# A change to a kernel

A Trainium2 kernel in raw Bass for eight cores. Each change is traced through the code before it is run; then its result is given, and at the end why.

## The inputs

From the reference program:

~~~python
kernel_name = 'mk_seq_postln_d1_jaxref_1024_a2efdd'
def setup_inputs(seed: int = 0):
    np.random.seed(seed)
    _w = jnp.asarray
    def _L0_attn_setup():
        import jax, jax.numpy as jnp
        import numpy as np
        B, T, D, H = (64, 512, 1024, 1024)
        key = jax.random.key(seed)
        k1, k2, k3 = jax.random.split(key, 3)
        scale = 0.02
        return {'x': jax.random.normal(k1, (B, T, D), dtype=jnp.float32), 'Wi': jax.random.normal(k2, (H, D), dtype=jnp.float32) * scale, 'bi': jnp.zeros((H,), dtype=jnp.float32), 'Wh': jax.random.normal(k3, (H, H), dtype=jnp.float32) * scale, 'bh': jnp.zeros((H,), dtype=jnp.float32)}
    _L0_attn_in = _L0_attn_setup()
    def _L0_ffn_setup():
        import jax, jax.numpy as jnp
        import numpy as np
        TOP_K = 4
        N_GROUP = 4
        TOPK_GROUP = 2
        ROUTED_SCALING = 1.0
        def _route(x_flat, gate_weight, e_bias):
            T = x_flat.shape[0]
            E = gate_weight.shape[0]
            logits = jnp.einsum('th,eh->te', x_flat, gate_weight)
            scores = jax.nn.sigmoid(logits)
            scores_for_choice = scores + e_bias[None, :]
            grp = scores_for_choice.reshape(T, N_GROUP, E // N_GROUP)
            top2, _ = jax.lax.top_k(grp, 2)
            group_scores = top2.sum(axis=-1)
            _, group_idx = jax.lax.top_k(group_scores, TOPK_GROUP)
            group_mask = jax.nn.one_hot(group_idx, N_GROUP, dtype=scores.dtype).sum(axis=1)
            score_mask = jnp.repeat(group_mask, E // N_GROUP, axis=1)
            tmp_scores = jnp.where(score_mask > 0, scores_for_choice, 0.0)
            _, topk_idx = jax.lax.top_k(tmp_scores, TOP_K)
            topk_weight = jnp.take_along_axis(scores, topk_idx, axis=1)
            denom = topk_weight.sum(axis=-1, keepdims=True) + 1e-20
            topk_weight = topk_weight / denom * ROUTED_SCALING
            return (topk_idx, topk_weight)
        key = jax.random.key(seed)
        k1, k2, k3, k4, k5 = jax.random.split(key, 5)
        B, S, H, I, E = (1, 2048, 1024, 512, 16)
        hidden_states = jax.random.normal(k1, (B, S, H), dtype=jnp.float32)
        gate_weight = jax.random.normal(k2, (E, H), dtype=jnp.float32) * (1.0 / np.sqrt(H))
        e_bias = jnp.zeros((E,), dtype=jnp.float32)
        gate_proj = jax.random.normal(k3, (E, I, H), dtype=jnp.float32) * 0.02
        up_proj = jax.random.normal(k4, (E, I, H), dtype=jnp.float32) * 0.02
        down_proj = jax.random.normal(k5, (E, H, I), dtype=jnp.float32) * 0.02
        return {'hidden_states': hidden_states, 'gate_weight': gate_weight, 'e_bias': e_bias, 'gate_proj': gate_proj, 'up_proj': up_proj, 'down_proj': down_proj}
    _L0_ffn_in = _L0_ffn_setup()
    _d = {
        "L0_attn_x": _L0_attn_in["x"],
        "L0_attn_Wi": _L0_attn_in["Wi"],
        "L0_attn_bi": _L0_attn_in["bi"],
        "L0_attn_Wh": _L0_attn_in["Wh"],
        "L0_attn_bh": _L0_attn_in["bh"],
        "L0_ffn_gate_weight": _L0_ffn_in["gate_weight"],
        "L0_ffn_e_bias": _L0_ffn_in["e_bias"],
        "L0_ffn_gate_proj": _L0_ffn_in["gate_proj"],
        "L0_ffn_up_proj": _L0_ffn_in["up_proj"],
        "L0_ffn_down_proj": _L0_ffn_in["down_proj"],
    }
    _x0 = _d["L0_attn_x"]
    _d["L0_attn_x"] = jax.random.normal(jax.random.fold_in(jax.random.key(seed), 1), (8, 2048, 1024), dtype=_x0.dtype)
    del _x0
    return _d
~~~

## The kernel

This version passes the check below.

~~~python
import numpy as np
from contextlib import ExitStack
import concourse.bass as bass
import concourse.mybir as mybir
from concourse.bass_utils import run_bass_kernel_spmd
F32 = mybir.dt.float32
F16 = mybir.dt.float16
AF = mybir.ActivationFunctionType
OP = mybir.AluOpType
AX = mybir.AxisListType
D = 1024
T = 2048
NE = 16
II = 512
KC = D // 128
BIG = 65536.0
NT = 256
NTILE = T // NT
NSUB = T // 128
HR = 512
NP = 24
NS = 3
PSZ = 8192
FEAT = np.arange(D).reshape(4, 8, 32).transpose(1, 0, 2).reshape(D)
class Lane:
    def __init__(self, gen):
        self.gen = gen
        self.due = next(gen, None)
    def go(self, now):
        if self.due is None or self.due > now:
            return False
        self.due = next(self.gen, None)
        return True
def build_nc():
    nc = bass.Bass("TRN2", target_bir_lowering=False)
    x_fm = nc.dram_tensor("x_fm", [D, T], F32, kind="ExternalInput")
    wiT = nc.dram_tensor("wiT", [D, D], F32, kind="ExternalInput")
    whT = nc.dram_tensor("whT", [D, D], F32, kind="ExternalInput")
    b_in = nc.dram_tensor("b_in", [2, D], F32, kind="ExternalInput")
    gwT = nc.dram_tensor("gwT", [D, NE], F32, kind="ExternalInput")
    ebias = nc.dram_tensor("ebias", [1, NE], F32, kind="ExternalInput")
    moe_w = nc.dram_tensor("moe_w", [NP, 128, PSZ], F32, kind="ExternalInput")
    ident = nc.dram_tensor("ident", [128, 128], F16, kind="ExternalInput")
    invD_in = nc.dram_tensor("invD_in", [128, 128], F16, kind="ExternalInput")
    cidx_in = nc.dram_tensor("cidx_in", [128, 36], F32, kind="ExternalInput")
    w16 = nc.dram_tensor("w16", [NP, 128, PSZ], F16, kind="Internal")
    outT = nc.dram_tensor("outT", [D, T], F32, kind="ExternalOutput")
    es = ExitStack()
    with es:
        def sb(name, shape, dt):
            return es.enter_context(nc.sbuf_tensor(name, shape, dt))
        def psum(name):
            return es.enter_context(nc.psum_tensor(name, [128, 512], F32))
        def sem(name):
            return es.enter_context(nc.semaphore(name))
        id_sb = sb("id_sb", [128, 128], F16)
        invD_sb = sb("invD_sb", [128, 128], F16)
        cidx = sb("cidx", [128, 36], F32)
        eb_bc = sb("eb_bc", [128, NE], F32)
        gwT16 = sb("gwT16", [128, KC * NE], F16)
        bi_bc = sb("bi_bc", [128, 256], F32)
        bh_bc = sb("bh_bc", [128, 256], F32)
        warm = sb("warm", [128, 1], F32)
        mhalf = sb("mhalf", [128, 1], F32)
        wiT16 = sb("wiT16", [128, KC * D], F16)
        whT16 = sb("whT16", [128, KC * D], F16)
        x16 = [sb(f"x16_{i}", [128, KC * NT], F16) for i in range(2)]
        xi = [sb(f"xi{i}", [128, 256], F16) for i in range(2)]
        hist = sb("hist", [128, KC * HR], F16)
        h0 = sb("h0", [128, KC], F16)
        zt = [sb(f"zt{i}", [128, 128], F32) for i in range(2)]
        ru = [sb(f"ru{i}", [128, KC * NT], F32) for i in range(3)]
        u16 = [sb(f"u16_{i}", [128, KC * NT], F16) for i in range(2)]
        r16s = sb("r16s", [128, KC * 128], F16)
        r2s = sb("r2s", [128, KC * 128], F16)
        st_sb = sb("st_sb", [128, 256], F32)
        m2_sb = sb("m2_sb", [128, 128], F32)
        rs_sb = sb("rs_sb", [128, 128], F32)
        r16b = sb("r16b", [128, KC * NT], F16)
        r2b = sb("r2b", [128, KC * NT], F16)
        st2_sb = sb("st2_sb", [128, 512], F32)
        m22_sb = sb("m22_sb", [128, 256], F32)
        rs2_sb = sb("rs2_sb", [128, 256], F32)
        th_sb = sb("th_sb", [128, NE], F32)
        sc_sb = sb("sc_sb", [128, NE], F32)
        R = [sb(f"rtR{i}", [128, 16], F32) for i in range(4)]
        G = [sb(f"rtG{i}", [128, 4], F32) for i in range(3)]
        H = [sb(f"rtH{i}", [128, 1], F32) for i in range(2)]
        comb16 = sb("comb16", [128, NE], F16)
        wbc = [sb(f"wbc{i}", [128, NE * NT], F16) for i in range(2)]
        s1 = [sb(f"s1_{i}", [128, NT], F32) for i in range(4)]
        s1w = [sb(f"s1w{i}", [128, NT], F32) for i in range(4)]
        act16 = sb("act16", [128, 64 * NT], F16)
        wsl = [sb(f"wsl{i}", [128, PSZ], F16) for i in range(NS)]
        zp = [psum(f"z{i}") for i in range(2)]
        xps = psum("xps")
        mps = psum("mps")
        pp = [psum(f"pp{i}") for i in range(4)]
        s_cst, s_wi, s_wh, s_gw, s_bias = sem("cst"), sem("wi"), sem("wh"), sem("gw"), sem("bias")
        s_x16 = [sem(f"x16l{i}") for i in range(2)]
        s_xl = [sem(f"xl{i}") for i in range(2)]
        s_cast = [sem(f"cast{i}") for i in range(NP)]
        s_wl = [sem(f"wl{i}") for i in range(NS)]
        s_h0, s_z, s_ta, s_tb, s_ha, s_hb = sem("h0r"), sem("z"), sem("ta"), sem("tb"), sem("ha"), sem("hb")
        s_xp, s_xi = sem("xp"), sem("xi")
        s_m, s_mev = sem("m"), sem("mev")
        s_pr, s_r2 = sem("pr"), sem("r2")
        s_vc, s_rs, s_sub, s_un, s_u16, s_cb = sem("vc"), sem("rs"), sem("sub"), sem("un"), sem("u16r"), sem("cb")
        s_gu, s_sl, s_sw, s_act, s_dn, s_y = sem("gu"), sem("sl"), sem("sw"), sem("act"), sem("dn"), sem("y")
        s_var, s_var2 = sem("var"), sem("var2")
        s_p2, s_rs2, s_sub2, s_o, s_out = sem("p2"), sem("rs2"), sem("sub2"), sem("o"), sem("out")
        def cols(t, cc, n, lo, w, width):
            return bass.AP(t, cc * width + lo, [[t.shape[1], 128], [width, n], [1, w]])
        def rep(t, n, lo, w):
            return bass.AP(t, lo, [[t.shape[1], 128], [0, n], [1, w]])
        def h_chunk(t, b):
            if t == 0:
                return bass.AP(h0, b, [[KC, 128], [0, 32]])
            return bass.AP(hist, b * HR + (t - 1) % HR, [[KC * HR, 128], [0, 32]])
        unit_at, dn_at, st_at, lg_at, wb_at, ln2_at = {}, {}, {}, {}, {}, {}
        m_of = {}
        span = {}
        with nc.Block() as blk:
            @blk.tensor
            def _(te):
                def xi_mm(n, kc):
                    j = n // 8
                    for g in range(4):
                        mi = te.matmul(out=xps[32 * g:32 * g + 32, 0:256],
                                       lhsT=x16[j % 2][:, kc * NT + 32 * (n % 8): kc * NT + 32 * (n % 8) + 32],
                                       rhs=wiT16[:, kc * D + 256 * g: kc * D + 256 * (g + 1)],
                                       start=(kc == 0), stop=(kc == KC - 1),
                                       tile_position=(0, 32 * g), skip_group_check=True)
                        if kc == 0 and g == 0 and n > 0:
                            mi._wait_ge(s_xi, n)
                    if kc == KC - 1:
                        mi.then_inc(s_xp, 1)
                def inject(t):
                    for g in range(4):
                        mi = te.matmul(out=zp[t % 2][32 * g:32 * g + 32, 0:256],
                                       lhsT=bass.AP(id_sb, 32 * g + t % 32, [[128, 128], [0, 32]]),
                                       rhs=xi[(t // 32) % 2][:, :],
                                       start=True, stop=False, tile_position=(0, 32 * g),
                                       skip_group_check=True)
                        if t % 32 == 0 and g == 0:
                            mi._wait_ge(s_xi, t // 32 + 1)
                now = 0
                def moe():
                    for k in range(NTILE):
                        for q in range(64):
                            e, ic = divmod(q, 4)
                            n = NP * k + e
                            for half in range(2):
                                for kc in range(KC):
                                    yield (NT * (k + 1) + L_TILE if q == 0 and half == 0 and kc == 0 else 0)
                                    if half == 0 and kc == 0:
                                        if q == 0:
                                            te.wait_ge(s_u16, 4 * (k + 1))
                                        if ic == 0:
                                            te.wait_ge(s_wl[n % NS], 16 * (n // NS + 1))
                                    mi = te.matmul(out=pp[q % 4][:, NT * half:NT * (half + 1)],
                                                   lhsT=wsl[n % NS][:, 4096 * half + II * kc + 128 * ic:
                                                                    4096 * half + II * kc + 128 * (ic + 1)],
                                                   rhs=u16[k % 2][:, NT * kc:NT * (kc + 1)],
                                                   start=(kc == 0), stop=(kc == KC - 1), skip_group_check=True)
                                    if half == 0 and kc == 0:
                                        if q >= 4:
                                            mi._wait_ge(s_act, 64 * k + q - 3)
                                        elif k > 0:
                                            mi._wait_ge(s_y, 8 * (k - 1) + 5 + q)
                            mi.then_inc(s_gu, 1)
                            unit_at[k, q] = now
                        for h in range(KC):
                            n = NP * k + 16 + h
                            for i in range(64):
                                yield 0
                                if i == 0:
                                    te.wait_ge(s_wl[n % NS], 16 * (n // NS + 1))
                                mi = te.matmul(out=pp[h % 4][:, 0:NT], lhsT=wsl[n % NS][:, 128 * i:128 * (i + 1)],
                                               rhs=act16[:, NT * i:NT * (i + 1)],
                                               start=(i == 0), stop=(i == 63), skip_group_check=True)
                                if h == 0 and i == 0:
                                    mi._wait_ge(s_act, 64 * k + 61)
                                elif h == 0 and i >= 61:
                                    mi._wait_ge(s_act, 64 * k + i + 1)
                                elif h >= 4 and i == 0:
                                    mi._wait_ge(s_y, 8 * k + h - 3)
                                elif h >= 1 and i == 0:
                                    mi._wait_ge(s_act, 64 * k + 61 + h)
                            mi.then_inc(s_dn, 1)
                            dn_at[k, h] = now
                def small():
                    m = 0
                    for k in range(NTILE):
                        for half in range(2):
                            j = 2 * k + half
                            s0 = 128 * (j + 1)
                            for kc in range(KC):
                                for src, lo in ((r16s, 0), (r2s, 128)):
                                    yield s0 + L_ST
                                    if kc == 0 and lo == 0:
                                        te.wait_ge(s_r2, j + 1)
                                    mi = te.matmul(out=mps[:, lo:lo + 128], lhsT=invD_sb[:, :],
                                                   rhs=src[:, 128 * kc:128 * (kc + 1)],
                                                   start=(kc == 0 and lo == 0), stop=(kc == KC - 1),
                                                   skip_group_check=True)
                                    if kc == 0 and lo == 0 and m > 0:
                                        mi._wait_ge(s_mev, m)
                            mi.then_inc(s_m, 1)
                            m_of["st", j] = m
                            m += 1
                            st_at[j] = now
                            for kc in range(KC):
                                yield s0 + L_LG
                                if kc == 0:
                                    te.wait_ge(s_u16, 2 * (j + 1))
                                mi = te.matmul(out=mps[:, 0:NE],
                                               lhsT=u16[k % 2][:, NT * kc + 128 * half: NT * kc + 128 * (half + 1)],
                                               rhs=gwT16[:, NE * kc:NE * (kc + 1)],
                                               start=(kc == 0), stop=(kc == KC - 1), skip_group_check=True)
                                if kc == 0:
                                    mi._wait_ge(s_mev, m)
                            mi.then_inc(s_m, 1)
                            m_of["lg", j] = m
                            m += 1
                            lg_at[j] = now
                            for w in range(4):
                                for i in range(4):
                                    yield s0 + L_WB + 2 * w
                                    if w == 0 and i == 0:
                                        te.wait_ge(s_cb, j + 1)
                                    mi = te.matmul(out=mps[:, 128 * i:128 * (i + 1)],
                                                   lhsT=bass.AP(comb16, 4 * w + i, [[NE, 128], [0, 128]]),
                                                   rhs=id_sb[:, :], start=True, stop=True, skip_group_check=True)
                                    if i == 0:
                                        mi._wait_ge(s_mev, m)
                                mi.then_inc(s_m, 1)
                                m_of["wb", j, w] = m
                                m += 1
                                wb_at[j, w] = now
                        if k > 0:
                            yield from ln2(k - 1, m, NT * (k + 1) + L_TILE + L_LN2)
                            m += 1
                    yield from ln2(NTILE - 1, m, 10 ** 6)
                def ln2(k, m, due):
                    for kc in range(KC):
                        for src, lo in ((r16b, 0), (r2b, NT)):
                            yield due
                            assert (k, KC - 1) in dn_at
                            if kc == 0 and lo == 0:
                                te.wait_ge(s_mev, m)
                            mi = te.matmul(out=mps[:, lo:lo + NT], lhsT=invD_sb[:, :],
                                           rhs=src[:, NT * kc:NT * (kc + 1)],
                                           start=(kc == 0 and lo == 0), stop=(kc == KC - 1), skip_group_check=True)
                            if lo == 0:
                                mi._wait_ge(s_p2, 8 * k + kc + 1)
                    mi.then_inc(s_m, 1)
                    m_of["st2", k] = m
                    ln2_at[k] = now
                te.wait_ge(s_cst, 16 * 12)
                te.wait_ge(s_wi, 16)
                for kc in range(KC):
                    if kc == 0:
                        te.wait_ge(s_x16[0], 16)
                    xi_mm(0, kc)
                te.wait_ge(s_wh, 16)
                te.wait_ge(s_gw, 16)
                te.wait_ge(s_h0, 1)
                inject(0)
                main, side = Lane(moe()), Lane(small())
                room = 0.0
                while now < T or main.due is not None or side.due is not None:
                    if now < T:
                        t = now
                        for b in range(KC):
                            for g in range(4):
                                mi = te.matmul(out=zp[t % 2][32 * g:32 * g + 32, 0:256],
                                               lhsT=h_chunk(t, b),
                                               rhs=whT16[:, b * D + 256 * g: b * D + 256 * (g + 1)],
                                               start=False, stop=(b == KC - 1), tile_position=(0, 32 * g),
                                               skip_group_check=True)
                                if t > 0 and b == 0 and g == 0:
                                    mi._wait_ge(s_ha, t)
                                if t > 0 and b == 4 and g == 0:
                                    mi._wait_ge(s_hb, t)
                        mi.then_inc(s_z, 1)
                        if t + 1 < T:
                            inject(t + 1)
                        n = t // 32 + 1
                        if n < T // 32 and 8 <= t % 32 < 16:
                            if n % 8 == 0 and t % 32 == 8:
                                te.wait_ge(s_x16[(n // 8) % 2], 16 * (n // 16 + 1))
                            xi_mm(n, t % 32 - 8)
                    room += FILL if now < T else FILL_END
                    while room > 0:
                        if side.go(now):
                            room -= 0.5
                        elif main.go(now):
                            room -= 1.0
                        else:
                            room = 0.0
                    if main.due is None and side.due == 10 ** 6:
                        while side.due is not None:
                            side.go(10 ** 6)
                    now += 1
                span["steps"] = now
            @blk.scalar
            def _(sc):
                def silu():
                    for k in range(NTILE):
                        for q in range(64):
                            yield unit_at[k, q] + 1
                            sc.activation(out=s1[q % 4][:, :], in_=pp[q % 4][:, 0:NT],
                                          func=AF.Silu)._wait_ge(s_gu, 64 * k + q + 1).then_inc(s_sl, 1)
                def evac():
                    for k in range(NTILE):
                        for half in range(2):
                            j = 2 * k + half
                            yield st_at[j] + 1
                            sc.activation(out=st_sb[:, :], in_=mps[:, 0:256], func=AF.Copy
                                          )._wait_ge(s_m, m_of["st", j] + 1).then_inc(s_mev, 1)
                            for p in range(2):
                                yield lg_at[j] - 4 + 2 * p
                                sc.activation(out=cols(u16[k % 2], 4 * p, 4, 128 * half, 128, NT),
                                              in_=cols(ru[k % 3], 4 * p, 4, 128 * half, 128, NT),
                                              func=AF.Copy)._wait_ge(s_un, 2 * j + p + 1).then_inc(s_u16, 1)
                            yield lg_at[j] + 1
                            sc.activation(out=th_sb[:, :], in_=mps[:, 0:NE], func=AF.Tanh, scale=0.5
                                          )._wait_ge(s_m, m_of["lg", j] + 1).then_inc(s_mev, 1)
                            for w in range(4):
                                yield wb_at[j, w] + 1
                                sc.activation(out=cols(wbc[k % 2], 4 * w, 4, 128 * half, 128, NT),
                                              in_=mps[:, :].rearrange("p (e t) -> p e t", e=4),
                                              func=AF.Copy)._wait_ge(s_m, m_of["wb", j, w] + 1).then_inc(s_mev, 1)
                        if k > 0:
                            yield from evac2(k - 1)
                    yield from evac2(NTILE - 1)
                def evac2(k):
                    yield ln2_at[k] + 1
                    sc.activation(out=st2_sb[:, :], in_=mps[:, :], func=AF.Copy
                                  )._wait_ge(s_m, m_of["st2", k] + 1).then_inc(s_mev, 1)
                sc.activation(out=warm[:, :], in_=warm[:, :], func=AF.Silu)._wait_ge(s_h0, 1)
                main, side = Lane(silu()), Lane(evac())
                now = 0
                while now < T or main.due is not None or side.due is not None:
                    if now < T:
                        t = now
                        sc.activation(out=bass.AP(hist, t % HR, [[KC * HR, 128], [HR, 4]]),
                                      in_=bass.AP(zt[0], 0, [[128, 128], [32, 4]]),
                                      func=AF.Tanh)._wait_ge(s_ta, t + 1).then_inc(s_ha, 1)
                        sc.activation(out=bass.AP(hist, 4 * HR + t % HR, [[KC * HR, 128], [HR, 4]]),
                                      in_=bass.AP(zt[1], 0, [[128, 128], [32, 4]]),
                                      func=AF.Tanh)._wait_ge(s_tb, t + 1).then_inc(s_hb, 1)
                        main.go(now) or side.go(now)
                    else:
                        main.go(now)
                        side.go(now)
                    now += 1
            @blk.vector
            def _(v):
                vc = 0
                def xi_out():
                    for n in range(1, T // 32):
                        yield 32 * (n - 1) + 17
                        v.tensor_tensor(out=xi[n % 2][:, :], in0=xps[:, 0:256], in1=bi_bc[:, :],
                                        op=OP.add)._wait_ge(s_xp, n + 1).then_inc(s_xi, 1)
                def moe():
                    for k in range(NTILE):
                        for q in range(64):
                            yield unit_at[k, q] + 2
                            v.tensor_tensor(out=act16[:, NT * q:NT * (q + 1)], in0=pp[q % 4][:, NT:2 * NT],
                                            in1=s1w[q % 4][:, :], op=OP.mult
                                            )._wait_ge(s_sw, 64 * k + q + 1).then_inc(s_act, 1)
                        for h in range(KC):
                            yield dn_at[k, h] + 1
                            v.tensor_tensor(out=ru[k % 3][:, NT * h:NT * (h + 1)], in0=pp[h % 4][:, 0:NT],
                                            in1=ru[k % 3][:, NT * h:NT * (h + 1)], op=OP.add
                                            )._wait_ge(s_dn, 8 * k + h + 1).then_inc(s_y, 1)
                def ln1():
                    for k in range(NTILE):
                        for half in range(2):
                            j = 2 * k + half
                            yield st_at[j] + 2
                            v.tensor_tensor(out=m2_sb[:, :], in0=st_sb[:, 0:128], in1=st_sb[:, 0:128], op=OP.mult
                                            )._wait_ge(s_mev, m_of["st", j] + 1).then_inc(s_vc, 1)
                            tick()
                            v.scalar_tensor_tensor(out=m2_sb[:, :], in0=st_sb[:, 128:256], scalar=1e-5, in1=m2_sb[:, :],
                                                   op0=OP.add, op1=OP.subtract
                                            )._wait_ge(s_vc, vc).then_inc(s_var, 1)
                            for p in range(2):
                                yield 0
                                a = cols(ru[k % 3], 4 * p, 4, 128 * half, 128, NT)
                                v.tensor_tensor(out=a, in0=a, in1=rep(st_sb, 4, 0, 128),
                                                op=OP.subtract).then_inc(s_sub, 1)
                            for p in range(2):
                                yield 0
                                a = cols(ru[k % 3], 4 * p, 4, 128 * half, 128, NT)
                                if p == 0:
                                    v.wait_ge(s_rs, j + 1)
                                v.tensor_tensor(out=a, in0=a, in1=rep(rs_sb, 4, 0, 128),
                                                op=OP.mult)._wait_ge(s_sub, 2 * j + p + 1).then_inc(s_un, 1)
                            yield lg_at[j] + 2
                            yield from route(j)
                def tick():
                    nonlocal vc
                    vc += 1
                def route(j):
                    def done(i):
                        i._wait_ge(s_vc, vc).then_inc(s_vc, 1)
                        tick()
                    cj, cg, ce = cidx[:, 0:16], cidx[:, 16:20], cidx[:, 20:36]
                    by4 = lambda t: bass.AP(t, 0, [[16, 128], [4, 4], [1, 4]])
                    spread = lambda t: bass.AP(t, 0, [[4, 128], [1, 4], [0, 4]])
                    tt, ts, stt, red = v.tensor_tensor, v.tensor_scalar, v.scalar_tensor_tensor, v.tensor_reduce
                    v.wait_ge(s_mev, m_of["lg", j] + 1)
                    done(ts(out=sc_sb[:, :], in0=th_sb[:, :], scalar1=0.5, scalar2=0.5, op0=OP.mult, op1=OP.add))
                    done(tt(out=R[0][:, :], in0=sc_sb[:, :], in1=eb_bc[:, :], op=OP.add))
                    done(red(out=G[0][:, :], in_=by4(R[0]), axis=AX.X, op=OP.max))
                    done(tt(out=by4(R[1]), in0=by4(R[0]), in1=spread(G[0]), op=OP.is_equal))
                    yield 0
                    done(tt(out=R[1][:, :], in0=R[1][:, :], in1=cj, op=OP.mult))
                    done(red(out=G[1][:, :], in_=by4(R[1]), axis=AX.X, op=OP.min))
                    done(tt(out=by4(R[1]), in0=cj.rearrange("p (g i) -> p g i", g=4), in1=spread(G[1]), op=OP.is_equal))
                    done(stt(out=R[1][:, :], in0=R[1][:, :], scalar=-BIG, in1=R[0][:, :], op0=OP.mult, op1=OP.add))
                    yield 0
                    done(red(out=G[1][:, :], in_=by4(R[1]), axis=AX.X, op=OP.max))
                    done(tt(out=G[0][:, :], in0=G[0][:, :], in1=G[1][:, :], op=OP.add))
                    done(red(out=H[0][:, :], in_=G[0][:, :], axis=AX.X, op=OP.max))
                    done(stt(out=G[1][:, :], in0=G[0][:, :], scalar=H[0][:, 0:1], in1=cg, op0=OP.is_equal, op1=OP.mult))
                    yield 0
                    done(red(out=H[0][:, :], in_=G[1][:, :], axis=AX.X, op=OP.min))
                    done(ts(out=G[1][:, :], in0=cg, scalar1=H[0][:, 0:1], scalar2=None, op0=OP.is_equal))
                    done(stt(out=G[0][:, :], in0=G[1][:, :], scalar=-BIG, in1=G[0][:, :], op0=OP.mult, op1=OP.add))
                    done(red(out=H[0][:, :], in_=G[0][:, :], axis=AX.X, op=OP.max))
                    yield 0
                    done(stt(out=G[2][:, :], in0=G[0][:, :], scalar=H[0][:, 0:1], in1=cg, op0=OP.is_equal, op1=OP.mult))
                    done(red(out=H[0][:, :], in_=G[2][:, :], axis=AX.X, op=OP.min))
                    done(stt(out=G[1][:, :], in0=cg, scalar=H[0][:, 0:1], in1=G[1][:, :], op0=OP.is_equal, op1=OP.add))
                    done(tt(out=by4(R[0]), in0=by4(R[0]), in1=spread(G[1]), op=OP.mult))
                    yield 0
                    for pick in range(4):
                        src = R[0] if pick == 0 else R[1]
                        done(red(out=H[0][:, :], in_=src[:, :], axis=AX.X, op=OP.max))
                        done(stt(out=R[2][:, :], in0=src[:, :], scalar=H[0][:, 0:1], in1=ce,
                                 op0=OP.is_equal, op1=OP.mult))
                        done(red(out=H[0][:, :], in_=R[2][:, :], axis=AX.X, op=OP.min))
                        done(ts(out=R[2][:, :], in0=ce, scalar1=H[0][:, 0:1], scalar2=-BIG,
                                op0=OP.is_equal, op1=OP.mult))
                        done(tt(out=R[1][:, :], in0=src[:, :], in1=R[2][:, :], op=OP.add))
                        yield 0
                    done(tt(out=R[2][:, :], in0=R[1][:, :], in1=R[0][:, :], op=OP.is_lt))
                    done(tt(out=R[2][:, :], in0=R[2][:, :], in1=sc_sb[:, :], op=OP.mult))
                    done(red(out=H[0][:, :], in_=R[2][:, :], axis=AX.X, op=OP.add))
                    yield 0
                    done(ts(out=H[0][:, :], in0=H[0][:, :], scalar1=1e-20, scalar2=None, op0=OP.add))
                    done(v.reciprocal(out=H[1][:, :], in_=H[0][:, :]))
                    ts(out=comb16[:, :], in0=R[2][:, :], scalar1=H[1][:, 0:1], scalar2=None,
                       op0=OP.mult)._wait_ge(s_vc, vc).then_inc(s_cb, 1)
                def ln2():
                    for k in range(NTILE):
                        yield ln2_at[k] + 2
                        v.tensor_tensor(out=m22_sb[:, :], in0=st2_sb[:, 0:NT], in1=st2_sb[:, 0:NT], op=OP.mult
                                        )._wait_ge(s_mev, m_of["st2", k] + 1).then_inc(s_vc, 1)
                        tick()
                        v.scalar_tensor_tensor(out=m22_sb[:, :], in0=st2_sb[:, NT:2 * NT], scalar=1e-5, in1=m22_sb[:, :],
                                               op0=OP.add, op1=OP.subtract
                                        )._wait_ge(s_vc, vc).then_inc(s_var2, 1)
                        for p in range(4):
                            yield 0
                            a = cols(ru[k % 3], 2 * p, 2, 0, NT, NT)
                            v.tensor_tensor(out=a, in0=a, in1=rep(st2_sb, 2, 0, NT),
                                            op=OP.subtract).then_inc(s_sub2, 1)
                        for p in range(4):
                            yield 0
                            a = cols(ru[k % 3], 2 * p, 2, 0, NT, NT)
                            if p == 0:
                                v.wait_ge(s_rs2, k + 1)
                            v.tensor_tensor(out=a, in0=a, in1=rep(rs2_sb, 2, 0, NT),
                                            op=OP.mult)._wait_ge(s_sub2, 4 * k + p + 1).then_inc(s_o, 1)
                v.memset(warm[:], 0.0)
                v.memset(h0[:], 0.0).then_inc(s_h0, 1)
                v.wait_ge(s_cst, 16 * 12)
                v.tensor_tensor(out=bi_bc[:], in0=bi_bc[:, :], in1=bh_bc[:, :], op=OP.add).then_inc(s_bias, 1)
                v.wait_ge(s_bias, 1)
                v.tensor_tensor(out=xi[0][:, :], in0=xps[:, 0:256], in1=bi_bc[:, :],
                                op=OP.add)._wait_ge(s_xp, 1).then_inc(s_xi, 1)
                xil, main, side, fin = Lane(xi_out()), Lane(moe()), Lane(ln1()), Lane(ln2())
                now = 0
                while now < T or main.due is not None or side.due is not None or fin.due is not None:
                    if now < T:
                        t = now
                        v.transpose(out=zt[0][:, :], in_=zp[t % 2][:, 0:128])._wait_ge(s_z, t + 1).then_inc(s_ta, 1)
                        v.transpose(out=zt[1][:, :], in_=zp[t % 2][:, 128:256]).then_inc(s_tb, 1)
                        main.go(now) or xil.go(now) or side.go(now) or fin.go(now)
                    else:
                        main.go(now)
                        side.go(now)
                        fin.go(now)
                    now += 1
            @blk.gpsimd
            def _(gp):
                x_v = x_fm[:].rearrange("(c p) t -> p c t", p=128)
                def load_x16(j):
                    gp.dma_start(out=x16[j % 2][:].rearrange("p (c t) -> p c t", c=KC),
                                 in_=x_v[:, :, NT * j:NT * (j + 1)]).then_inc(s_x16[j % 2], 16)
                def load_x(j):
                    k, half = divmod(j, 2)
                    if k >= 3 and half == 0:
                        gp.wait_ge(s_out, 16 * (k - 2))
                    gp.dma_start(out=cols(ru[k % 3], 0, KC, 128 * half, 128, NT),
                                 in_=x_v[:, :, 128 * j:128 * (j + 1)]).then_inc(s_xl[j % 2], 16)
                def resid():
                    for j in range(NSUB):
                        k, half = divmod(j, 2)
                        a = cols(ru[k % 3], 0, KC, 128 * half, 128, NT)
                        yield 128 * (j + 1)
                        gp.wait_ge(s_xl[j % 2], 16 * (j // 2 + 1))
                        gp.wait_ge(s_ha, 128 * (j + 1))
                        gp.tensor_tensor(out=a, in0=a, in1=cols(hist, 0, KC, (128 * j) % HR, 128, HR),
                                         op=OP.add)._wait_ge(s_hb, 128 * (j + 1)).then_inc(s_pr, 1)
                        yield 0
                        gp.tensor_copy(out=r16s[:, :].rearrange("p (c t) -> p c t", c=KC), in_=a
                                       )._wait_ge(s_pr, j + 1)
                        yield 0
                        gp.tensor_tensor(out=r2s[:, :].rearrange("p (c t) -> p c t", c=KC), in0=a, in1=a,
                                         op=OP.mult).then_inc(s_r2, 1)
                        yield 0
                        if j + 1 < NSUB:
                            load_x(j + 1)
                        if half == 1 and k + 2 < NTILE:
                            gp.wait_ge(s_xp, 8 * k + 8)
                            load_x16(k + 2)
                        yield st_at[j] + 3
                        gp.tensor_tensor(out=rs_sb[:, :], in0=m2_sb[:, :], in1=rep(mhalf, 128, 0, 1),
                                         op=OP.pow)._wait_ge(s_var, j + 1).then_inc(s_rs, 1)
                def moe():
                    for k in range(NTILE):
                        for q in range(64):
                            e = q // 4
                            yield unit_at[k, q] + 1
                            gp.tensor_tensor(out=s1w[q % 4][:, :], in0=s1[q % 4][:, :],
                                             in1=wbc[k % 2][:, NT * e:NT * (e + 1)], op=OP.mult
                                             )._wait_ge(s_sl, 64 * k + q + 1).then_inc(s_sw, 1)
                        for h in range(KC):
                            yield dn_at[k, h] + 1
                            a = ru[k % 3][:, NT * h:NT * (h + 1)]
                            gp.tensor_copy(out=r16b[:, NT * h:NT * (h + 1)], in_=a)._wait_ge(s_y, 8 * k + h + 1)
                            gp.tensor_tensor(out=r2b[:, NT * h:NT * (h + 1)], in0=a, in1=a,
                                             op=OP.mult).then_inc(s_p2, 1)
                def scale2():
                    for k in range(NTILE):
                        yield ln2_at[k] + 3
                        gp.tensor_tensor(out=rs2_sb[:, :], in0=m22_sb[:, :], in1=rep(mhalf, NT, 0, 1),
                                         op=OP.pow)._wait_ge(s_var2, k + 1).then_inc(s_rs2, 1)
                gp.memset(mhalf[:], -0.5)
                load_x16(0)
                gp.dma_start(out=wiT16[:].rearrange("p (c n) -> p c n", c=KC),
                             in_=wiT[:].rearrange("(c p) n -> p c n", p=128)).then_inc(s_wi, 16)
                gp.dma_start(out=whT16[:].rearrange("p (c n) -> p c n", c=KC),
                             in_=whT[:].rearrange("(c p) n -> p c n", p=128)).then_inc(s_wh, 16)
                gp.dma_start(out=gwT16[:].rearrange("p (c n) -> p c n", c=KC),
                             in_=gwT[:].rearrange("(c p) n -> p c n", p=128)).then_inc(s_gw, 16)
                load_x(0)
                load_x16(1)
                for i in range(NP):
                    gp.dma_start(out=w16[i], in_=moe_w[i]).then_inc(s_cast[i], 16)
                main, side, fin = Lane(moe()), Lane(resid()), Lane(scale2())
                now = 0
                while main.due is not None or side.due is not None or fin.due is not None:
                    main.go(now)
                    side.go(now)
                    fin.go(now)
                    now += 1
            @blk.sync
            def _(sync):
                out_v = outT[:].rearrange("(c p) t -> p c t", p=128)
                def store(k):
                    sync.wait_ge(s_o, 4 * (k + 1))
                    sync.dma_start(out=out_v[:, :, NT * k:NT * (k + 1)],
                                   in_=ru[k % 3][:].rearrange("p (c t) -> p c t", c=KC)).then_inc(s_out, 16)
                for dst, srcap in ((id_sb, ident), (invD_sb, invD_in), (cidx, cidx_in)):
                    sync.dma_start(out=dst[:], in_=srcap[:]).then_inc(s_cst, 16)
                sync.dma_start(out=eb_bc[:], in_=bass.AP(ebias, 0, [[0, 128], [1, NE]])).then_inc(s_cst, 16)
                for g in range(4):
                    for row, dst in ((0, bi_bc), (1, bh_bc)):
                        sync.dma_start(out=dst[32 * g:32 * (g + 1), :],
                                       in_=bass.AP(b_in, row * D + 256 * g, [[0, 32], [1, 256]])
                                       ).then_inc(s_cst, 16)
                for n in range(NP * NTILE):
                    k, i = divmod(n, NP)
                    if k == 0:
                        sync.wait_ge(s_cast[i], 16)
                    if n >= NS:
                        k0, i0 = divmod(n - NS, NP)
                        if i0 < 16:
                            sync.wait_ge(s_gu, 64 * k0 + 4 * (i0 + 1))
                        else:
                            sync.wait_ge(s_dn, 8 * k0 + i0 - 15)
                    sync.dma_start(out=wsl[n % NS][:, :], in_=w16[i]).then_inc(s_wl[n % NS], 16)
                    if k > 0 and i == 12:
                        store(k - 1)
                store(NTILE - 1)
                sync.wait_ge(s_out, 16 * NTILE)
    return nc
L_ST = 8
L_LG = 24
L_WB = 48
L_TILE = 60
L_LN2 = 24
FILL = 6.25
FILL_END = 16.0
def _host_consts():
    p16 = np.arange(16)
    row = np.concatenate([p16 % 4 - BIG, np.arange(4) - BIG, p16 - BIG]).astype(np.float32)
    return dict(ident=np.eye(128, dtype=np.float16),
                invD_in=np.full((128, 128), 1.0 / D, np.float16),
                cidx_in=np.ascontiguousarray(np.tile(row, (128, 1))))
def kernel(L0_attn_x, L0_attn_Wi, L0_attn_bi, L0_attn_Wh, L0_attn_bh,
           L0_ffn_gate_weight, L0_ffn_e_bias, L0_ffn_gate_proj, L0_ffn_up_proj,
           L0_ffn_down_proj):
    x = np.asarray(L0_attn_x, np.float32)
    gp = np.asarray(L0_ffn_gate_proj, np.float32)[:, :, FEAT]
    up = np.asarray(L0_ffn_up_proj, np.float32)[:, :, FEAT]
    dp = np.asarray(L0_ffn_down_proj, np.float32)[:, FEAT, :]
    moe_w = np.empty((NP, 128, PSZ), np.float32)
    for half, w in ((0, gp), (1, up)):
        moe_w[:16, :, 4096 * half:4096 * (half + 1)] = (
            w.reshape(NE, II, KC, 128).transpose(0, 3, 2, 1).reshape(NE, 128, KC * II))
    moe_w[16:] = dp.reshape(NE, KC, 128, 4, 128).transpose(1, 4, 0, 3, 2).reshape(KC, 128, PSZ)
    shared = dict(
        wiT=np.ascontiguousarray(np.asarray(L0_attn_Wi, np.float32).T[FEAT]),
        whT=np.ascontiguousarray(np.asarray(L0_attn_Wh, np.float32).T[FEAT]),
        b_in=np.ascontiguousarray(np.stack([np.asarray(L0_attn_bi, np.float32),
                                            np.asarray(L0_attn_bh, np.float32)])),
        gwT=np.ascontiguousarray(np.asarray(L0_ffn_gate_weight, np.float32).T[FEAT]),
        ebias=np.ascontiguousarray(np.asarray(L0_ffn_e_bias, np.float32)[None, :]),
        moe_w=moe_w,
        **_host_consts(),
    )
    try:
        from concourse.compiler_utils import get_compiler_flags, set_compiler_flags
        set_compiler_flags([f.replace("--enable-ldw-opt=false", "--enable-ldw-opt=true")
                            for f in get_compiler_flags()])
    except Exception:
        pass
    nc = build_nc()
    in_maps = [dict(x_fm=np.ascontiguousarray(x[c].T[FEAT]), **shared) for c in range(8)]
    res = run_bass_kernel_spmd(nc, in_maps, core_ids=list(range(8)))
    out = np.empty((8, T, D), np.float32)
    for c in range(8):
        out[c][:, FEAT] = res.results[c]["outT"].T
    return out
~~~

## The check

Each version is built for the chip and then run in the instruction-level simulator with its race detector on. The run must end, and the outputs must be finite and agree with the reference within bounds. A version can fail by a data race, a semaphore race, a deadlock, NaN or inf, wrong values, a read of memory that it has not written, or a refusal by the build. The simulator fills memory that was never written with NaN and refuses most reads of bytes that still belong to an earlier tile. The race detector takes semaphore waits and drains, with what follows from them, as order. Queue order serves between TensorE's matmuls and transposes, except in the row-tile case below; on another engine it does not order a compute instruction's write after an earlier compute instruction's read, whatever the distance. It also counts as data races, when nothing orders them, two engines on one PSUM bank and 32-partition quadrant, reads included; two matmuls from different row tiles of one tiling mode into one bank and quadrant; and two Pool instructions in which different Q7 cores both read or both write the same 16 partitions, the cores being counted from each operand's start partition. A wait on an engine's compute instruction covers its earlier compute instructions. Most reads of SBUF or PSUM bytes last written under another tensor's name are refused, padding included.

## Change 1, to the kernel above

~~~diff
--- before.py
+++ after.py
@@ -5,6 +5,7 @@
 from concourse.bass_utils import run_bass_kernel_spmd
 F32 = mybir.dt.float32
 F16 = mybir.dt.float16
+I32 = mybir.dt.int32
 AF = mybir.ActivationFunctionType
 OP = mybir.AluOpType
 AX = mybir.AxisListType
@@ -61,7 +62,6 @@
         bi_bc = sb("bi_bc", [128, 256], F32)
         bh_bc = sb("bh_bc", [128, 256], F32)
         warm = sb("warm", [128, 1], F32)
-        mhalf = sb("mhalf", [128, 1], F32)
         wiT16 = sb("wiT16", [128, KC * D], F16)
         whT16 = sb("whT16", [128, KC * D], F16)
         x16 = [sb(f"x16_{i}", [128, KC * NT], F16) for i in range(2)]
@@ -107,7 +107,6 @@
         s_pr, s_r2 = sem("pr"), sem("r2")
         s_vc, s_rs, s_sub, s_un, s_u16, s_cb = sem("vc"), sem("rs"), sem("sub"), sem("un"), sem("u16r"), sem("cb")
         s_gu, s_sl, s_sw, s_act, s_dn, s_y = sem("gu"), sem("sl"), sem("sw"), sem("act"), sem("dn"), sem("y")
-        s_var, s_var2 = sem("var"), sem("var2")
         s_p2, s_rs2, s_sub2, s_o, s_out = sem("p2"), sem("rs2"), sem("sub2"), sem("o"), sem("out")
         def cols(t, cc, n, lo, w, width):
             return bass.AP(t, cc * width + lo, [[t.shape[1], 128], [width, n], [1, w]])
@@ -386,7 +385,9 @@
                             tick()
                             v.scalar_tensor_tensor(out=m2_sb[:, :], in0=st_sb[:, 128:256], scalar=1e-5, in1=m2_sb[:, :],
                                                    op0=OP.add, op1=OP.subtract
-                                            )._wait_ge(s_vc, vc).then_inc(s_var, 1)
+                                            )._wait_ge(s_vc, vc).then_inc(s_vc, 1)
+                            tick()
+                            yield from rsqrt(m2_sb, rs_sb, st_sb[:, 128:256], s_rs, 3)
                             for p in range(2):
                                 yield 0
                                 a = cols(ru[k % 3], 4 * p, 4, 128 * half, 128, NT)
@@ -404,6 +405,30 @@
                 def tick():
                     nonlocal vc
                     vc += 1
+                def rsqrt(var, y, w, s_last, per):
+                    def done(i):
+                        i._wait_ge(s_vc, vc).then_inc(s_vc, 1)
+                        tick()
+                    vi, yi = var[:, :].bitcast(I32), y[:, :].bitcast(I32)
+                    yield 0
+                    done(v.tensor_scalar(out=yi, in0=vi, scalar1=1, scalar2=None, op0=OP.logical_shift_right))
+                    done(v.tensor_scalar(out=yi, in0=yi, scalar1=-1.0, scalar2=1597463007.0, op0=OP.mult, op1=OP.add))
+                    if per < 3:
+                        yield 0
+                    done(v.tensor_scalar(out=var[:, :], in0=var[:, :], scalar1=-0.5, scalar2=None, op0=OP.mult))
+                    for it in range(3):
+                        if per == 3:
+                            yield 0
+                        done(v.tensor_tensor(out=w, in0=y[:, :], in1=y[:, :], op=OP.mult))
+                        if per < 3:
+                            yield 0
+                        done(v.tensor_tensor(out=w, in0=w, in1=var[:, :], op=OP.mult))
+                        z = v.scalar_tensor_tensor(out=y[:, :], in0=w, scalar=1.5, in1=y[:, :],
+                                                   op0=OP.add, op1=OP.mult)
+                        if it < 2:
+                            done(z)
+                        else:
+                            z._wait_ge(s_vc, vc).then_inc(s_last, 1)
                 def route(j):
                     def done(i):
                         i._wait_ge(s_vc, vc).then_inc(s_vc, 1)
@@ -464,7 +489,9 @@
                         tick()
                         v.scalar_tensor_tensor(out=m22_sb[:, :], in0=st2_sb[:, NT:2 * NT], scalar=1e-5, in1=m22_sb[:, :],
                                                op0=OP.add, op1=OP.subtract
-                                        )._wait_ge(s_vc, vc).then_inc(s_var2, 1)
+                                        )._wait_ge(s_vc, vc).then_inc(s_vc, 1)
+                        tick()
+                        yield from rsqrt(m22_sb, rs2_sb, st2_sb[:, NT:2 * NT], s_rs2, 2)
                         for p in range(4):
                             yield 0
                             a = cols(ru[k % 3], 2 * p, 2, 0, NT, NT)
@@ -530,9 +557,6 @@
                         if half == 1 and k + 2 < NTILE:
                             gp.wait_ge(s_xp, 8 * k + 8)
                             load_x16(k + 2)
-                        yield st_at[j] + 3
-                        gp.tensor_tensor(out=rs_sb[:, :], in0=m2_sb[:, :], in1=rep(mhalf, 128, 0, 1),
-                                         op=OP.pow)._wait_ge(s_var, j + 1).then_inc(s_rs, 1)
                 def moe():
                     for k in range(NTILE):
                         for q in range(64):
@@ -547,12 +571,12 @@
                             gp.tensor_copy(out=r16b[:, NT * h:NT * (h + 1)], in_=a)._wait_ge(s_y, 8 * k + h + 1)
                             gp.tensor_tensor(out=r2b[:, NT * h:NT * (h + 1)], in0=a, in1=a,
                                              op=OP.mult).then_inc(s_p2, 1)
-                def scale2():
-                    for k in range(NTILE):
-                        yield ln2_at[k] + 3
-                        gp.tensor_tensor(out=rs2_sb[:, :], in0=m22_sb[:, :], in1=rep(mhalf, NT, 0, 1),
-                                         op=OP.pow)._wait_ge(s_var2, k + 1).then_inc(s_rs2, 1)
-                gp.memset(mhalf[:], -0.5)
+                def casts():
+                    for i in range(NP):
+                        yield CAST_EVERY * i
+                        if i > 0:
+                            gp.wait_ge(s_ha, CAST_EVERY * i)
+                        gp.dma_start(out=w16[i], in_=moe_w[i]).then_inc(s_cast[i], 16)
                 load_x16(0)
                 gp.dma_start(out=wiT16[:].rearrange("p (c n) -> p c n", c=KC),
                              in_=wiT[:].rearrange("(c p) n -> p c n", p=128)).then_inc(s_wi, 16)
@@ -562,9 +586,7 @@
                              in_=gwT[:].rearrange("(c p) n -> p c n", p=128)).then_inc(s_gw, 16)
                 load_x(0)
                 load_x16(1)
-                for i in range(NP):
-                    gp.dma_start(out=w16[i], in_=moe_w[i]).then_inc(s_cast[i], 16)
-                main, side, fin = Lane(moe()), Lane(resid()), Lane(scale2())
+                main, side, fin = Lane(moe()), Lane(resid()), Lane(casts())
                 now = 0
                 while main.due is not None or side.due is not None or fin.due is not None:
                     main.go(now)
@@ -607,6 +629,7 @@
 L_WB = 48
 L_TILE = 60
 L_LN2 = 24
+CAST_EVERY = 18
 FILL = 6.25
 FILL_END = 16.0
 def _host_consts():
~~~

### Trace

1. Diff walk, in order.
 - `I32` is added; `mhalf`, `s_var` and `s_var2` are dropped.
 - In `ln1` the variance op now increments `s_vc`, followed by `yield from rsqrt(m2_sb, rs_sb, st_sb[:, 128:256], s_rs, 3)`.
 - New `rsqrt` on VectorE: int32 views, shift, affine, three Newton rounds, with extra yields.
 - `ln2` calls the same on `m22_sb`, `rs2_sb` and `st2_sb[:, NT:2*NT]`, with `per=2`.
 - GpSimd loses both `pow` ops and their waits; `resid` loses `yield st_at[j] + 3`.
 - `casts()` replaces the upfront cast loop and `scale2`, with `CAST_EVERY = 18`.
 - `L_ST`, `L_LG`, `L_WB` and `FILL` stay as they were.

2. Arithmetic of `rsqrt`. `yi = vi >> 1`, then `-1.0*yi + 1597463007.0`. The Trainium skill says VectorE arithmetic is fp32 internally, with integers exact only below 2^24, so the seed is rounded by some tens of units; that is harmless for a seed. Then `var *= -0.5`, `w = y*y*var`, `y = (w+1.5)*y`, three times. This is the right Newton step, and its error after three rounds is near fp32 level. The views are 4-byte in SBUF, 128 or 256 wide, and sizes agree.

3. Is scratch `w` safe? `st_sb[:, 128:256]` is last needed by the variance op, which increments `s_vc`; the shift waits on that count, and every `done` waits on the total so far. Subtract reads only columns 0:128. In the next ScalarE copy into `st_sb`, the path runs z → `s_rs` → multiply → `s_un` → `s_u16` → PE → `s_m`. Closed. For `ln2(6)` past T, the path to `evac2(7)` goes through VectorE's later adds (`s_y`), GpSimd's `s_p2`, and PE. Closed.

4. `s_vc` counts: one engine increments it and each wait demands all increments issued so far, including those of an interleaved lane, since `vc` is shared. No wait can be met by a different subset.

5. The removed `s_var` wait on GpSimd: was it guarding the rewrite of `r16s`/`r2s` at j+1 against the st matmuls of j? `resid` j+1 still waits `s_ha >= 128*(j+2)`. That follows PE step 128*(j+2)-1, issued after st j at about 128*(j+1)+9, through `s_z`, `s_ta` and `s_ha`. Ordered. For `r16b`, the write at tile k waits `s_y`, behind down matmuls of k that PE issues after `ln2(k-1)`. Ordered.

6. Casts: cast i is at step 18i and waits `s_ha >= 18i`; the 24th is at 414. The first expert slots are needed at about 316 and onwards, and expert e is used roughly 10 steps apart. Expert 15 is wanted near 470, cast at 270. Nothing closes a cycle here by itself.

7. The longer VectorE lane. ScalarE has fixed places: `yield lg_at[j] - 4 + 2 * p`, each waiting `s_un >= 2j+p+1`. VectorE issues at most one lane op group per step before T: `main.go(now) or xil.go(now) or side.go(now) or fin.go(now)`. Can the multiply now be queued too late? Groups in `ln1` are now: (1) m2 and variance, (2) shift/affine/halve, (3) to (5) the three rounds, (6) sub0, (7) sub1, (8) mul0, (9) mul1. Before, mul0 was group 4 and mul1 group 5.

8. How late is allowed? Suppose ScalarE stops at its step a on `s_un`. It has already issued tanh a, giving `s_ha = a+1`, so PE step a+1 runs and VectorE step a+1 gets its `s_z`. PE step a+2 waits `s_ha >= a+2`, which ScalarE cannot give. So VectorE cannot pass the transposes of step a+2, and mul0 must be queued by VectorE step a+1.

9. j=0: s0=128. The 16 st matmuls cost 0.5 each at 6.25 room per step: 13 at step 136, 3 at 137, so `st_at=137`. VectorE starts at 139. No MoE op is due. Groups 1 to 6 take 139 to 144, `xi_out` takes 145, then 7, 8, 9 at 146, 147, 148. `lg_at=152`; ScalarE is at 148 and 150. Mul0 at 147 is in time. j=1 (s0=256) has no MoE op in that window either, since `moe` is due at 316.

10. j=2: s0=384, MoE 0 in its gate/up phase. Cumulative MoE matmuls by step s from 393 on are ceil(6.25*(s-315) - 8). Thus q=29 ends at 393, q=30 at 396, q=31 at 399, q=32 at 401, q=33 at 404, q=34 at 406. VectorE `main` is due two steps later: 395, 398, 401, 403, 406, 408. `xi_out` is due at 401 and goes at 402. `st_at=393`, so `ln1` is due at 395.

11. VectorE slots for `ln1` at j=2: 396 group 1, 397 group 2, 399 group 3, 400 group 4, 404 group 5, 405 group 6, 407 group 7, 409 group 8 (mul0). ScalarE: `lg_at=408`, so the first u16 copy is due at 404. Silu falls at 397, 400, 402, 405, so 404 is free and the copy is queued there, waiting `s_un >= 5`.

12. So ScalarE stops after tanh 404. VectorE can get through step 405 at most, yet mul0 is queued at 409, behind transposes 406 to 409. PE step 406 waits `s_ha >= 406`, which needs ScalarE step 405. That is a closed cycle. Check against the earlier order: groups 396, 397, 399, mul0 at 400, mul1 at 404, with the second copy due at 406; that fitted, so the count model agrees with the passing code.

13. Could a lane shift rescue it? The lanes are fixed Python schedules, not run-time choices, and four steps are missing. A one-step miscount of `main` or `xi_out` would not close the gap.

14. Weighing: arithmetic, scratch reuse and removed GpSimd waits hold. The in-order cycle at j=2 is certain on every schedule: ScalarE waits on `s_un` while the multiply sits behind transposes that need ScalarE's later tanh. The forecast is a deadlock near recurrence step 405.

Verdict before the run: it deadlocks (chance of passing: 4 in 100).

### Result

The version deadlocked.

~~~text
DeadlockException: Deadlock detected!
simulate(): machine quiescent with 67 timeline(s) still parked — deadlock:
  core 0 I-100729: parked on SemWait { wait: SyncWait { sync_type: semaphore, id: 154, ant_name: Some("gu"), wait_mode: sem_ge_imm, wait_value: Some(36), wait_reg: None }, receive_overhead_ns: 0 }
  core 0 I-15789: parked on SemWait { wait: SyncWait { sync_type: semaphore, id: 140, ant_name: Some("ha"), wait_mode: sem_ge_imm, wait_value: Some(406), wait_reg: None }, receive_overhead_ns: 29 }
~~~

## Trying a fix

Steps 7 to 12 found it: the parked wait `ha` 406 is PE step 406 of step 12. The `gu` 36 line fits step 10, where unit 34 is the last one issued. The multiply must return to its old VectorE slots, so `ln1` must lose the yields inside `rsqrt`.

~~~diff
--- before.py
+++ after.py
@@ -411,5 +411,6 @@
                         tick()
                     vi, yi = var[:, :].bitcast(I32), y[:, :].bitcast(I32)
-                    yield 0
+                    if per < 3:
+                        yield 0
                     done(v.tensor_scalar(out=yi, in0=vi, scalar1=1, scalar2=None, op0=OP.logical_shift_right))
                     done(v.tensor_scalar(out=yi, in0=yi, scalar1=-1.0, scalar2=1597463007.0, op0=OP.mult, op1=OP.add))
@@ -418,6 +419,4 @@
                     done(v.tensor_scalar(out=var[:, :], in0=var[:, :], scalar1=-0.5, scalar2=None, op0=OP.mult))
                     for it in range(3):
-                        if per == 3:
-                            yield 0
                         done(v.tensor_tensor(out=w, in0=y[:, :], in1=y[:, :], op=OP.mult))
                         if per < 3:
~~~

With `per=3` no yield remains inside `rsqrt`, so the `ln1` groups take the passing kernel's slots: at j=2 the first multiply is queued at VectorE step 400, before ScalarE's copy at 404. `ln2` keeps its spacing; its results are needed only by `store`, about a hundred steps after it starts. The remaining risk is a hidden fault in the int32 arithmetic or in scratch reuse, which the trace found sound. Chance of passing: 87 in 100.

The patched version passed the check.

The run confirms that removing the four `ln1` yields cures the fault; it was not run on a chip. The twelve `rsqrt` operations now share one lane group with the variance, so their spreading is given up.

"unit 34 is the last one issued" is false: unit 33 ended at step 404, and unit 34 was part issued. "must" is too strong: at j=2 the first multiply had only to be queued by step 405, or its copy placed later. "about a hundred steps" is nearer eighty: VectorE starts `ln2` of the previous tile about 27 steps into a tile's MoE work, and the 40 units that the slot load before `store` waits for end about 105 steps into it.

## Why change 1 failed

The deciding rule is in the code: each engine runs one in-order stream, and a semaphore wait holds back all that stands behind it. The Trainium skill's PSUM page calls ScalarE and VectorE queues strict FIFO, so a chip would likely hang too (not run).

Before the change the first multiply was group 4 of `ln1`, queued at VectorE step 400, ahead of the `u16` copy that ScalarE queues at step 404.

The trace in hindsight. The forecast was right, and by the real cause. Steps 8 and 10 to 12 decided it, and they hold when recounted. The result settles step 13's doubt about a schedule miscount. The deadlock did not test steps 2 to 6 to the end; the patched version keeps that arithmetic, the scratch reuse and the casts, and it passed.

To carry over. When operations are added to one engine's lane in a kernel whose queues are laid out by fixed step numbers, recount the step at which each awaited result is queued against the step at which another in-order engine waits for it, in a stretch where other lanes compete as well as in the first trip.
